# A change to a kernel

A Trainium2 kernel in Tile for eight cores. Each change is traced through the code before it is run; then its result is given, and at the end why.

## The reference

~~~python
import numpy as np
import jax
import jax.numpy as jnp
def _softmax(x, axis=-1):
    return jax.nn.softmax(x, axis=axis)
def _gelu(x):
    return jax.nn.gelu(x, approximate=True)
def _silu(x):
    return jax.nn.silu(x)
def _sigmoid(x):
    return jax.nn.sigmoid(x)
def _layernorm(x, axis=-1, eps=1e-5):
    m = jnp.mean(x, axis=axis, keepdims=True)
    v = jnp.var(x, axis=axis, keepdims=True)
    return (x - m) / jnp.sqrt(v + eps)
def _scatter_add(tgt, idx, src, axis=0):
    return tgt.at[idx].add(src)
def _segment_sum(src, seg, n):
    return jax.ops.segment_sum(src, seg, n)
kernel_name = 'mk_conv_preact_d1_conv_nchw512_4d1f68'
def setup_float32(seed: int = 0):
    np.random.seed(seed)
    _w = jnp.asarray
    def _rec_inputs():
        import jax
        import jax.numpy as jnp
        _gk = jax.random.key(0)
        x = 7.22e-05 + 1 * jax.random.normal(jax.random.fold_in(_gk, 1), (16, 512, 32, 32), jnp.float32)
        return x
    x = _rec_inputs()
    def _L0_conv_setup():
        import jax, jax.numpy as jnp
        import numpy as np
        NUM_HEADS = 8
        HEAD_SIZE = 64
        N_EMBED = 512
        key = jax.random.key(0)
        ks = jax.random.split(key, 6)
        B, C, H, W = (16, N_EMBED, 32, 32)
        x = jax.random.normal(ks[0], (B, C, H, W), dtype=jnp.float32)
        s = 1.0 / np.sqrt(N_EMBED)
        Wq = jax.random.normal(ks[1], (NUM_HEADS, N_EMBED, HEAD_SIZE), dtype=jnp.float32) * s
        Wk = jax.random.normal(ks[2], (NUM_HEADS, N_EMBED, HEAD_SIZE), dtype=jnp.float32) * s
        Wv = jax.random.normal(ks[3], (NUM_HEADS, N_EMBED, HEAD_SIZE), dtype=jnp.float32) * s
        Wproj = jax.random.normal(ks[4], (NUM_HEADS * HEAD_SIZE, N_EMBED), dtype=jnp.float32) * s
        bproj = jax.random.normal(ks[5], (N_EMBED,), dtype=jnp.float32) * 0.01
        return {'x': x, 'Wq': Wq, 'Wk': Wk, 'Wv': Wv, 'Wproj': Wproj, 'bproj': bproj}
    _L0_conv_all = _L0_conv_setup()
    _L0_conv_in = {k: v for k, v in _L0_conv_all.items() if k in ('Wq', 'Wk', 'Wv', 'Wproj', 'bproj', )}
    del _L0_conv_all
    return {
        "x": x,
        "L0_conv_Wq": _L0_conv_in["Wq"],
        "L0_conv_Wk": _L0_conv_in["Wk"],
        "L0_conv_Wv": _L0_conv_in["Wv"],
        "L0_conv_Wproj": _L0_conv_in["Wproj"],
        "L0_conv_bproj": _L0_conv_in["bproj"],
    }
def reference_float32(x, L0_conv_Wq, L0_conv_Wk, L0_conv_Wv, L0_conv_Wproj, L0_conv_bproj):
    import jax
    import jax.numpy as jnp
    def _L0_conv_ref(x, Wq, Wk, Wv, Wproj, bproj):
        import jax, jax.numpy as jnp
        import numpy as np
        NUM_HEADS = 8
        HEAD_SIZE = 64
        N_EMBED = 512
        B, C, H, W = x.shape
        T = H * W
        xs = jnp.reshape(x, (B, T, C))
        q = jnp.einsum('btc,hcd->bhtd', xs, Wq)
        k = jnp.einsum('btc,hcd->bhtd', xs, Wk)
        v = jnp.einsum('btc,hcd->bhtd', xs, Wv)
        scale = 1.0 / jnp.sqrt(jnp.asarray(HEAD_SIZE, dtype=x.dtype))
        scores = jnp.einsum('bhtd,bhsd->bhts', q, k) * scale
        att = jax.nn.softmax(scores, axis=-1)
        out = jnp.einsum('bhts,bhsd->bhtd', att, v)
        out = jnp.transpose(out, (0, 2, 1, 3)).reshape(B, T, -1)
        out = out @ Wproj + bproj
        return jnp.reshape(out, (B, C, H, W))
    def _gn(v, G=32, eps=1e-5):
        B_, C_, H_, W_ = v.shape
        g = v.reshape(B_, G, C_ // G, H_, W_)
        m = jnp.mean(g, axis=(2, 3, 4), keepdims=True)
        s = jnp.var(g, axis=(2, 3, 4), keepdims=True)
        return ((g - m) / jnp.sqrt(s + eps)).reshape(v.shape)
    def _ln_c(v, eps=1e-6):
        m = jnp.mean(v, axis=1, keepdims=True)
        s = jnp.var(v, axis=1, keepdims=True)
        return (v - m) / jnp.sqrt(s + eps)
    def _ln_t(v, eps=1e-5):
        m = jnp.mean(v, axis=-1, keepdims=True)
        s = jnp.var(v, axis=-1, keepdims=True)
        return (v - m) / jnp.sqrt(s + eps)
    def _to_tokens(v):
        B_, C_, H_, W_ = v.shape
        return v.reshape(B_, C_, H_ * W_).transpose(0, 2, 1)
    def _from_tokens(t, like):
        B_, C_, H_, W_ = like.shape
        return t.transpose(0, 2, 1).reshape(B_, C_, H_, W_)
    x = x + _L0_conv_ref(_gn(x), L0_conv_Wq, L0_conv_Wk, L0_conv_Wv, L0_conv_Wproj, L0_conv_bproj)
    return x
_drawn_inputs = setup_float32
def setup_float32(seed=0):
    import zlib
    import numpy as np
    out = dict(_drawn_inputs(seed))
    spreads = {}
    factors = {'L0_conv_bproj': 5.544}
    for name, (base, spread) in spreads.items():
        noise = np.random.default_rng([zlib.crc32(name.encode()), seed]).standard_normal(out[name].shape)
        drawn = base * np.exp(spread * noise) if base else spread * noise
        out[name] = jnp.asarray(drawn.astype(out[name].dtype))
    for name, factor in factors.items():
        out[name] = (out[name] * factor).astype(out[name].dtype)
    return out
def setup_inputs():
    return {k: jnp.asarray(v).astype(jnp.bfloat16) for k, v in setup_float32(0).items()}
def reference(**inputs):
    out = reference_float32(**{k: v.astype(jnp.float32) for k, v in inputs.items()})
    return jax.tree.map(lambda v: v.astype(jnp.bfloat16), out)
~~~

## The kernel

This version passes the check below.

~~~python
import concourse.tile as tile
import concourse.bass as bass
from concourse import mybir
from concourse.libnrt import PhysicalAddress, logical_to_physical_core_id
from concourse.kernels.custom_comms.operand import get_peer_info
from concourse.masks import make_identity
bf = mybir.dt.bfloat16
f32 = mybir.dt.float32
ALU = mybir.AluOpType
ACTF = mybir.ActivationFunctionType
ENG = mybir.EngineType
B_LOC, T, C, H, D, P = 2, 1024, 512, 8, 64, 128
TC = 256
NPAIR = H // 2
SCALE = 0.125
PJ_DL = {0: 46, 1: 56, 2: 70, 3: 84, 4: 101, 5: 114, 6: 120}
E_BUFS = 7
N_DRAM = 6
R_MIN, R_MAX = 1e-15, 1e15
TILES = [(c, p, 0, 2) for p in range(4) for c in range(2)] + [(u, p, 0, 2) for u in range(2, 7) for p in range(4)]
TILES += [(7, p, h, 1) for h in range(2) for p in range(4)]
STEPS = [(t, jj) for t, tile_ in enumerate(TILES) for jj in range(2 * tile_[3])]
START = [STEPS.index((t, 0)) for t in range(len(TILES))]
FIRST = {}
for _t, (_u, _p, _a, _n) in enumerate(TILES):
    FIRST.setdefault((_u, _p), START[_t])
def input_shard_spec():
    return {}
def _core(arm, r):
    base = arm.logical - arm.logical % 8
    phys = logical_to_physical_core_id((base + r) % 128, arm.node_id_4)
    return PhysicalAddress.from_phys(phys, node_id=arm.node_id_4)
def kernel(tc, ins, outs):
    nc = tc.nc
    out = outs[0].rearrange("b c h w -> b (c h w)").rearrange("b (t c) -> b t c", c=C)
    x = ins["x"].rearrange("b c h w -> b (c h w)").rearrange("b (t c) -> b t c", c=C)
    wq, wk, wv = (ins[f"L0_conv_W{n}"].rearrange("h (p j) d -> p h (j d)", j=4) for n in "qkv")
    wp = ins["L0_conv_Wproj"].rearrange("(k p) c -> p k c", p=P)
    bias = ins["L0_conv_bproj"][:]
    rounds = [(u, 0, 2) for u in range(N_DRAM)] + [(u, t, 1) for u in range(N_DRAM, 8) for t in range(2)]
    gat = [nc.dram_tensor(f"gat{i}", [8, 2 * P * C], bf) for i in range(N_DRAM)]
    pid = nc.sync.partition_id()
    with tc.sbuf_pool(name="const", bufs=1) as cp, \
         tc.sbuf_pool(name="big", bufs=1) as bp, \
         tc.sbuf_pool(name="work", bufs=2) as wkp, \
         tc.psum_pool(name="ps", bufs=2) as psp:
        ident = cp.tile([P, P], bf, name="ident")
        make_identity(nc, ident[:])
        blk = cp.tile([P, P], f32, name="blk")
        nc.vector.memset(blk[:], 0.0)
        for g in range(4):
            nc.vector.memset(blk[g * 32:(g + 1) * 32, g * 32:(g + 1) * 32], 1.0 / 32)
        mhalf = cp.tile([P, 8], f32, name="mhalf")
        nc.gpsimd.memset(mhalf[:], -0.5)
        xs = [bp.tile([P, 8, C], bf, name=f"xs{b}") for b in range(2)]
        w_sb = {}
        for nme in "kqv":
            w_sb[nme] = cp.tile([P, H, 4, D], bf, name=f"w{nme}")
        wp_sb = cp.tile([P, 4, C], bf, name="wp")
        bias_sb = cp.tile([P, C], bf, name="bias")
        def load_x(b, q, eng):
            eng.dma_start(
                out=xs[b][:, 2 * q:2 * q + 2, :],
                in_=x[bass.ds(pid * 2 + b, 1), q * 256:(q + 1) * 256, :].rearrange("o (a p) c -> p (o a) c", p=P))
        def load_w(nme, src, h0, h1, eng):
            eng.dma_start(out=w_sb[nme][:, h0:h1].rearrange("p h j d -> p h (j d)"), in_=src[:, h0:h1, :])
        for i in range(2):
            nc.sync.dma_start(out=xs[0][:, i, :], in_=x[bass.ds(pid * 2, 1), i * P:(i + 1) * P, :].rearrange("o p c -> p (o c)"))
        for q in range(1, 4):
            load_x(0, q, nc.sync)
        load_w("k", wk, 0, 2, nc.sync)
        load_w("q", wq, 0, 2, nc.sync)
        load_w("k", wk, 2, 8, nc.sync)
        load_w("q", wq, 2, 8, nc.sync)
        load_w("v", wv, 0, 8, nc.sync)
        for q in range(4):
            load_x(1, q, nc.sync)
        nc.sync.dma_start(out=wp_sb[:], in_=wp)
        nc.sync.dma_start(out=bias_sb[:], in_=bias.partition_broadcast(P))
        w2 = {nme: cp.tile([P, NPAIR, 4, 2, D], bf, name=f"w2{nme}") for nme in "kq"}
        def repack(nme, p, eng):
            src = w_sb[nme][:, 2 * p:2 * p + 2].rearrange("q h j d -> q j h d")
            if eng is nc.scalar:
                eng.copy(w2[nme][:, p], src)
            else:
                eng.tensor_copy(w2[nme][:, p], src)
        xT = [bp.tile([P, 4, T], bf, name=f"xT{b}") for b in range(2)]
        qT = [bp.tile([P, NPAIR, T], bf, name=f"qT{b}") for b in range(2)]
        kT = [bp.tile([P, NPAIR, T], bf, name=f"kT{b}") for b in range(2)]
        V = [bp.tile([P, 8, H, D + 1], bf, name=f"V{b}") for b in range(2)]
        xb = xs
        ys = [bp.tile([P, 2, C], bf, name=f"y{u}") for u in range(8)]
        for b in range(2):
            nc.gpsimd.memset(V[b][:, :, :, D:D + 1], 1.0)
        rall = cp.tile([P, len(TILES), 4], f32, name="rall")
        nc.gpsimd.memset(rall[:], 1.0)
        good = cp.tile([P, 1], f32, name="good")
        land = cp.tile([P, 8], f32, name="land")
        nc.gpsimd.memset(land[:], 1.0)
        ones = cp.tile([P, 1], f32, name="ones")
        nc.gpsimd.memset(ones[:], 1.0)
        xn_tiles = {}
        m_free = [0.0, 0.0]
        m_slot = {}
        clock = 0.0
        def mt(shape, dtype, key=None):
            assert m_free[-2] is not None, key
            m_slot[key] = len(m_free)
            m_free.append(None if key is not None else 0.0)
            return psp.tile(shape, dtype, name="m")
        class GN:
            def __init__(self, b, lo, n):
                self.b, self.lo, self.n = b, lo, n
                self.mv = wkp.tile([P, n, 2], f32, name="mv", bufs=3)
                self.st = {}
            def stats(self, i):
                self.st[i] = wkp.tile([P, 6], f32, name="st", bufs=4)
                nc.vector.bn_stats(self.st[i][:], xs[self.b][:, i, :])
            def aggr(self, i):
                k = i - self.lo
                nc.vector.bn_aggr(self.mv[:, k, :], self.st[i][:])
            def sq(self, i):
                mv = self.mv[:, i - self.lo]
                nc.vector.scalar_tensor_tensor(mv[:, 1:2], mv[:, 0:1], mv[:, 0:1], mv[:, 1:2], ALU.mult, ALU.add)
            def act_mean(self, i):
                k = i - self.lo
                t = wkp.tile([P, C], bf, name="junk")
                nc.scalar.activation(t[:], xs[self.b][:, i, :], ACTF.Identity, scale=1.0 / C,
                                     accum_out=self.mv[:, k, 0:1])
            def act_square(self, i):
                k = i - self.lo
                t = wkp.tile([P, C], bf, name="junk")
                nc.scalar.activation(t[:], xs[self.b][:, i, :], ACTF.Square, scale=float(C) ** -0.5,
                                     accum_out=self.mv[:, k, 1:2])
            def mm(self, scores=False):
                self.ps = psp.tile([P, self.n, 2], f32, name="sc", bufs=3) if scores else mt([P, self.n, 2], f32)
                nc.tensor.matmul(self.ps[:], blk[:], self.mv[:], start=True, stop=True)
            def fin(self, step, root):
                if step == 0:
                    self.gm = wkp.tile([P, self.n], f32, name="gm")
                    self.ve = wkp.tile([P, self.n], f32, name="ve")
                    if root == "sqrt":
                        nc.scalar.activation(self.ve[:], self.ps[:, :, 0], ACTF.Square)
                    nc.vector.tensor_copy(self.gm[:], self.ps[:, :, 0])
                    if root == "pow":
                        nc.vector.tensor_mul(self.ve[:], self.gm[:], self.gm[:])
                elif step == 1:
                    nc.vector.scalar_tensor_tensor(self.ve[:], self.ve[:], -1.0, self.ps[:, :, 1], ALU.mult, ALU.add)
                elif step == 2:
                    nc.vector.tensor_scalar(self.ve[:], self.ve[:], 0.0, 1e-5, ALU.max, ALU.add)
                elif step == 3:
                    self.rs = wkp.tile([P, self.n], f32, name="rs")
                    if root == "sqrt":
                        nc.scalar.activation(self.rs[:], self.ve[:], ACTF.Sqrt)
                    else:
                        nc.gpsimd.tensor_tensor(self.rs[:], self.ve[:], mhalf[:, 0:self.n], ALU.pow)
                elif step == 4:
                    if root == "sqrt":
                        nc.vector.reciprocal(self.rs[:], self.rs[:])
            def norm(self, i, eng):
                xn = wkp.tile([P, C], bf, name="xn", bufs=8)
                k = i - self.lo
                eng.tensor_scalar(xn[:], xs[self.b][:, i, :], self.gm[:, k:k + 1], self.rs[:, k:k + 1], ALU.subtract, ALU.mult)
                xn_tiles[self.b, i] = xn
        def XT(b, i, n=1, act=False, scores=False):
            ps = psp.tile([P, n, 4, P], bf, name="sc", bufs=3) if scores else mt([P, n, 4, P], bf, ("XT", b, i))
            for a in range(n):
                xn = xn_tiles[b, i + a]
                for j in range(4):
                    nc.tensor.transpose(ps[:, a, j, :], xn[:].rearrange("t (p j) -> t j p", j=4)[:, j, :], ident[:])
            dst = xT[b][:, :, i * P:(i + n) * P].rearrange("p j (a t) -> p j a t", a=n)
            src = ps[:].rearrange("p a j t -> p j a t")
            if act:
                nc.scalar.copy(dst, src)
            else:
                nc.vector.tensor_copy(dst, src)
            if not scores:
                m_free[m_slot["XT", b, i]] = clock + (0.75 if n == 1 else 1.0)
        held = {}
        def QK(which, b, p, n, half):
            if half == 0:
                held[which, b, p, n] = mt([P, 512], f32, (which.upper(), b, p, n))
            ps = held[which, b, p, n]
            for j in (2 * half, 2 * half + 1):
                nc.tensor.matmul(ps[:], w2[which][:, p, j].rearrange("q h d -> q (h d)"), xT[b][:, j, n * 512:(n + 1) * 512],
                                 start=(j == 0), stop=(j == 3))
            if half:
                dst = (qT if which == "q" else kT)[b]
                nc.vector.tensor_copy(dst[:, p, n * 512:(n + 1) * 512], ps[:])
        def VP(b, s, half):
            if half == 0:
                held["v", b, s] = mt([P, H, D], f32, ("V", b, s))
            ps = held["v", b, s]
            for j in (2 * half, 2 * half + 1):
                nc.tensor.matmul(ps[:], xT[b][:, j, s * P:(s + 1) * P], w_sb["v"][:, :, j, :],
                                 start=(j == 0), stop=(j == 3))
            if half:
                if (b, s) == (0, 0):
                    nc.scalar.copy(V[b][:, s, :, 0:D], ps[:])
                else:
                    nc.vector.tensor_copy(V[b][:, s, :, 0:D], ps[:])
        e_tiles = {}
        o_sb = {}
        def S(t, jj):
            u, p, t0, nt = TILES[t]
            b, c = divmod(u, 4)
            n = nt * P
            per = 512 // n
            if jj == 0:
                e_tiles[t] = wkp.tile([P, 2, 8, n], bf, name="e", bufs=E_BUFS)
            e = e_tiles[t]
            sc = psp.tile([P, 2, 512], f32, name="sc", bufs=3)
            for k in range(per):
                st = per * jj + k
                for hh in range(2):
                    nc.tensor.matmul(sc[:, hh, k * n:(k + 1) * n],
                                     kT[b][hh * D:(hh + 1) * D, p, st * P:(st + 1) * P],
                                     qT[b][hh * D:(hh + 1) * D, p, c * TC + t0 * P:c * TC + t0 * P + n], start=True, stop=True)
            nc.scalar.activation(e[:, :, per * jj:per * jj + per, :], sc[:].rearrange("p h (k t) -> p h k t", k=per),
                                 ACTF.Exp, scale=SCALE)
        o_ps = {}
        def AV(t, k, hh):
            u, p, t0, nt = TILES[t]
            b, c = divmod(u, 4)
            if (k, hh) == (0, 0):
                o_ps[t] = mt([P, 2, 2, D + 1], f32, ("AV", u, p, t0 + nt - 1, 1))
            if u not in o_sb:
                o_sb[u] = wkp.tile([P, 2, C], bf, name="O", bufs=5)
            o = o_ps[t]
            e = e_tiles[t]
            for s in range(8):
                nc.tensor.matmul(o[:, k, hh, :], e[:, hh, s, k * P:(k + 1) * P], V[b][:, s, 2 * p + hh, :],
                                 start=(s == 0), stop=(s == 7))
            if (k, hh) == (nt - 1, 1):
                r = rall[:, t, 0:2 * nt].rearrange("q (a h) -> q a h", h=2)
                nc.vector.reciprocal(r, o[:, 0:nt, :, D])
                nc.vector.tensor_mul(o_sb[u][:, t0:t0 + nt, p * P:(p + 1) * P].rearrange("t a (h d) -> t a h d", h=2),
                                     o[:, 0:nt, :, 0:D], r.unsqueeze(3).to_broadcast([P, nt, 2, D]))
        oT = {}
        def OT(u, n):
            ps = mt([P, n, 4, P], bf, ("OT", u))
            for tt in range(n):
                for k in range(4):
                    nc.tensor.transpose(ps[:, tt, k, :], o_sb[u][:, tt, k * P:(k + 1) * P], ident[:])
            for tt in range(n):
                t = wkp.tile([P, 4, P], bf, name="oT", bufs=4)
                nc.vector.tensor_copy(t[:], ps[:, tt])
                oT[u, tt] = t
        def PJ(u, tt, half):
            b, c = divmod(u, 4)
            if half == 0:
                held["p", u, tt] = mt([P, C], f32, ("PJ", u, tt))
            ps = held["p", u, tt]
            for k in (2 * half, 2 * half + 1):
                nc.tensor.matmul(ps[:], oT[u, tt][:, k, :], wp_sb[:, k, :], start=(k == 0), stop=(k == 3))
            if half:
                nc.vector.tensor_add(ys[u][:, tt, :], ps[:], xb[b][:, 2 * c + tt, :])
        def make_xb(b):
            nc.gpsimd.tensor_tensor(xb[b][:], xs[b][:], bias_sb[:].unsqueeze(1).to_broadcast([P, 8, C]), ALU.add)
        NS = len(STEPS)
        items = {}
        ends = {}
        follows = {}
        def add(name, deadline, earliest, cost, fn, deps=(), lag=0.0):
            items[name] = (deadline, earliest, cost, fn, deps, lag)
        def add2(name, deadline, earliest, fn, deps, lag):
            add(name + ("a",), deadline, earliest, 0.53, lambda: fn(0), deps, lag)
            add(name, deadline, earliest, 0.53, lambda: fn(1), [name + ("a",)])
        def emit(name):
            nonlocal clock
            if name in ends:
                return 0.0
            cost = items[name][2]
            for d in items[name][4]:
                if d not in ends:
                    cost += emit(d)
            items[name][3]()
            clock += items[name][2]
            if name in m_slot:
                m_free[m_slot[name]] = clock + {"XT": 1.0, "OT": 1.0, "AV": 0.85}.get(name[0], 1.0)
            ends[name] = clock
            return cost
        def takes(name):
            return name[-1] == "a" or name[0] in ("XT", "OT") or (name[0] == "AV" and name not in follows)
        def wait(name, k):
            deadline, earliest, cost, fn, deps, lag = items[name]
            if earliest > k or (name in follows and follows[name] not in ends) or (takes(name) and m_free[-2] is None):
                return None
            if any(d not in ends for d in deps):
                return None
            return max([0.0, m_free[-2] - clock if takes(name) else 0.0] + [ends[d] + lag - clock for d in deps])
        def settle():
            for n in order:
                if n not in ends and not takes(n) and (follows.get(n) in ends or n + ("a",) in ends):
                    emit(n)
        for b in range(2):
            lo = 40 * b
            for i in range(0, 8, 2):
                add(("XT", b, i), 38 + 2 * i, 30 + 2 * i, 0.54, lambda b=b, i=i: XT(b, i, 2))
            for p in range(4):
                for n in range(2):
                    add2(("K", b, p, n), FIRST[4 * b, p] - 3, lo, lambda h, b=b, p=p, n=n: QK("k", b, p, n, h),
                        [("XT", b, 4 * n + i) for i in (0, 2)], 0.9)
                    add2(("Q", b, p, n), FIRST[4 * b + 2 * n, p] - 3, lo, lambda h, b=b, p=p, n=n: QK("q", b, p, n, h),
                        [("XT", b, 4 * n + i) for i in (0, 2)], 0.9)
            for s in range(8):
                add2(("V", b, s), START[E_BUFS + 16 * b] - 4, lo, lambda h, b=b, s=s: VP(b, s, h), [("XT", b, s // 2 * 2)], 0.9)
        for t, (u, p, t0, nt) in enumerate(TILES):
            last = START[t + E_BUFS] - 2 if t + E_BUFS < len(TILES) else NS - 1
            quarters = [("AV", u, p, t0 + a, hh) for a in range(nt) for hh in range(2)]
            follows.update(zip(quarters[1:], quarters))
            for a in range(nt):
                for hh in range(2):
                    add(("AV", u, p, t0 + a, hh), last, START[t] + 2 * nt if t + 2 < len(TILES) else 2000, 0.27,
                        lambda t=t, a=a, hh=hh: AV(t, a, hh), [("V", u // 4, s) for s in range(8)] + [("S", t)], 1.9)
        for u in range(8):
            n = 2 if u < 7 else 1
            dl, k0 = (PJ_DL[u], FIRST[u, 3] + 4) if u < 7 else (140, 2000)
            add(("OT", u), dl, k0, 0.27 * n, lambda u=u, n=n: OT(u, n),
                [("AV", u, p, a, hh) for p in range(4) for a in range(n) for hh in range(2)], 1.0)
            for tt in range(n):
                add2(("PJ", u, tt), dl, k0, lambda h, u=u, tt=tt: PJ(u, tt, h), [("OT", u)], 0.85 + 0.3 * tt)
        due = {n: it[0] for n, it in items.items()}
        for n in reversed(list(items)):
            for d in items[n][4]:
                if d in due:
                    due[d] = min(due[d], due[n])
        order = sorted(items, key=lambda n: due[n])
        def run_filler(k, width):
            nonlocal budget, clock
            rate, need = 0.0, 0.0
            for n in order:
                if n not in ends and due[n] < 140:
                    need += items[n][2]
                    rate = max(rate, width * need / max(width, min(due[n], 127) - k))
            budget = min(budget, 0.3) + rate
            spent = 0.0
            while True:
                nxt = [n for n in order if n not in ends]
                if not nxt:
                    return
                forced = due[nxt[0]] <= k + width
                if not forced and budget <= 0.25:
                    return
                waits = [(n, wait(n, k + width - 1)) for n in nxt]
                pick, w = next(((n, w) for n, w in waits if w is not None and w <= 0.0), (None, 0.0))
                if pick is None and spent < 0.6 * width - 0.25:
                    late = [(w, n) for n, w in waits if w is not None and w <= 0.8]
                    if late:
                        w, pick = min(late, key=lambda e: e[0])
                if pick is None and forced:
                    waits = [(n, wait(n, 1000)) for n in nxt]
                    pick, w = next(((n, w) for n, w in waits if w is not None and (due[n] <= k + width or not takes(n))), (None, 0.0))
                if pick is None:
                    return
                clock += w
                used = w + emit(pick)
                spent += used
                budget -= used
        with tc.manual_schedule(engines={ENG.PE, ENG.DVE, ENG.Activation}):
            zero = wkp.tile([P, 256], bf, name="zero", bufs=1)
            nc.vector.memset(zero[:], 0.0)
            warm = wkp.tile([P, 1], f32, name="warm")
            nc.scalar.activation(warm[:], zero[:, 0:1], ACTF.Sqrt)
            w = psp.tile([P, 256], f32, name="sc", bufs=3)
            def heat(n):
                for _ in range(n):
                    nc.tensor.matmul(w[:], zero[:, 0:128], zero[:], start=True, stop=True)
            ga, gb = GN(0, 0, 4), GN(0, 4, 4)
            heat(26)
            for i in (0, 1):
                ga.stats(i)
            for i in (0, 1):
                ga.aggr(i)
            for i in (0, 1):
                ga.sq(i)
            ga.act_mean(2)
            ga.act_square(2)
            gb.act_mean(5)
            ga.stats(3)
            ga.aggr(3)
            ga.sq(3)
            gb.stats(4)
            ga.mm()
            ga.fin(0, "sqrt")
            gb.act_square(5)
            ga.fin(1, "sqrt")
            ga.fin(2, "sqrt")
            gb.aggr(4)
            gb.sq(4)
            ga.fin(3, "sqrt")
            ga.fin(4, "sqrt")
            gb.act_mean(7)
            gb.act_square(7)
            heat(12)
            for p in range(4):
                repack("k", p, nc.gpsimd)
                repack("q", p, nc.gpsimd)
            for i in range(4):
                ga.norm(i, nc.vector)
            for i in range(4):
                XT(0, i, act=i < 2, scores=i % 2 == 1)
                ends["XT", 0, i] = 0.0
                heat(1 if i < 3 else 4)
            gb.stats(6)
            gb.aggr(6)
            gb.sq(6)
            emit(("K", 0, 0, 0))
            gb.mm(True)
            for st in range(4):
                gb.fin(st, "sqrt")
            nc.scalar.activation(warm[:], zero[:, 0:1], ACTF.Exp)
            emit(("Q", 0, 0, 0))
            gb.fin(4, "sqrt")
            for i in range(4, 8):
                gb.norm(i, nc.vector)
            emit(("V", 0, 0))
            budget = 0.0
            clock = 10.0
            for group in [range(2)] + [range(k, k + 3) for k in range(2, NS, 3)]:
                for k in group:
                    t, jj = STEPS[k]
                    u, p, t0, nt = TILES[t]
                    for nme in (("K", u // 4, p, 0), ("K", u // 4, p, (jj * 512 // (nt * P)) // 4), ("Q", u // 4, p, (u % 4) // 2)):
                        if nme not in ends:
                            settle()
                            emit(nme)
                    S(t, jj)
                    if jj == 2 * nt - 1:
                        ends["S", t] = clock + 0.11 + 0.27 * (k - group[0] + 1)
                clock += 0.22 + 0.27 * len(group)
                for k in group:
                    if k == 8:
                        make_xb(0)
                    if k == 2:
                        g1 = GN(1, 0, 8)
                    if 2 <= k < 18 and k % 2 == 0:
                        i = (k - 2) // 2
                        g1.stats(i)
                        if i:
                            g1.aggr(i - 1)
                            g1.sq(i - 1)
                    if k == 18:
                        g1.aggr(7)
                        g1.sq(7)
                    if 26 <= k < 42 and k % 2 == 0:
                        g1.norm((k - 26) // 2, nc.vector)
                    if k == 42:
                        make_xb(1)
                if group[0] == 0:
                    XT(0, 4, 2)
                    XT(0, 6, 2)
                    for i in range(4, 8):
                        ends["XT", 0, i] = 0.0
                    emit(("V", 0, 1))
                    emit(("K", 0, 0, 1))
                    emit(("V", 0, 2))
                else:
                    _b=set(ends); run_filler(group[0], len(group)); print("STEP",group[0],round(budget,2),[("".join(map(str,n))) for n in ends if n not in _b])
                if 19 in group:
                    g1.mm(True)
                    for st in range(4):
                        g1.fin(st, "pow")
            settle()
            rest = [n for n in order if n not in ends]
            b, c = divmod(7, 4)
            pT = psp.tile([P, 4, P], bf, name="sc", bufs=3)
            ot = wkp.tile([P, 4, P], bf, name="oT", bufs=4)
            ps = psp.tile([P, C], f32, name="sc", bufs=3)
            def turn(lo, hi):
                for k in range(lo, hi):
                    nc.tensor.transpose(pT[:, k, :], o_sb[7][:, 1, k * P:(k + 1) * P], ident[:])
                nc.vector.tensor_copy(ot[:, lo:hi, :], pT[:, lo:hi, :])
            def late(p, tt):
                for nme in rest:
                    if nme[0] == "AV" and nme[2:4] == (p, tt):
                        emit(nme)
            def project(to, src, k):
                nc.tensor.matmul(to, src[:, k, :], wp_sb[:, k, :], start=False, stop=(k == 3))
            def residual(to, tt):
                nc.tensor.matmul(to, ident[:], xb[b][:, 2 * c + tt, :], start=True, stop=False)
            for p in range(4):
                late(p, 0)
            emit(("OT", 7))
            for p in range(3):
                late(p, 1)
            pa = mt([P, C], f32)
            residual(pa[:], 0)
            for k in range(4):
                project(pa[:], oT[7, 0], k)
            nc.scalar.copy(ys[7][:, 0, :], pa[:])
            residual(ps[:], 1)
            turn(0, 3)
            late(3, 1)
            for k in range(3):
                project(ps[:], ot, k)
            turn(3, 4)
            project(ps[:], ot, 3)
            nc.scalar.copy(ys[7][:, 1, :], ps[:])
            inr = wkp.tile([P, len(TILES) * 4], f32, name="inr", bufs=1)
            flat = rall[:].rearrange("q t k -> q (t k)")
            nc.vector.tensor_scalar(inr[:], flat, R_MIN, None, ALU.is_ge)
            nc.vector.scalar_tensor_tensor(inr[:], flat, R_MAX, inr[:], ALU.is_le, ALU.mult)
            nc.vector.tensor_reduce(good[:], inr[:], mybir.AxisListType.X, ALU.min)
        def slow(bi):
            nc.sync.dma_start(out=xs[0][:], in_=x[bass.ds(bi, 1), :, :].rearrange("o (a p) c -> p (o a) c", p=P))
            g = GN(0, 0, 8)
            for i in range(8):
                g.stats(i)
                g.aggr(i)
                g.sq(i)
            g.mm()
            for st in range(5):
                g.fin(st, "pow")
            for i in range(8):
                g.norm(i, nc.vector)
                XT(0, i)
            for p in range(NPAIR):
                for n in range(2):
                    for which in "kq":
                        for half in range(2):
                            QK(which, 0, p, n, half)
                        m_free[-1] = 0.0
            for s in range(8):
                for half in range(2):
                    VP(0, s, half)
                m_free[-1] = 0.0
            for i in range(8):
                ob = wkp.tile([P, 2, C], bf, name="O", bufs=5)
                for h in range(H):
                    p, hh = divmod(h, 2)
                    rows = slice(hh * D, (hh + 1) * D)
                    sc = psp.tile([P, 2, 512], f32, name="sc", bufs=3)
                    for n in range(2):
                        nc.tensor.matmul(sc[:, n, :], qT[0][rows, p, i * P:(i + 1) * P], kT[0][rows, p, n * 512:(n + 1) * 512],
                                         start=True, stop=True)
                    m = wkp.tile([P, 1], f32, name="m")
                    nc.vector.tensor_reduce(m[:], sc[:].rearrange("t n s -> t (n s)"), mybir.AxisListType.X, ALU.max)
                    nc.vector.tensor_scalar(m[:], m[:], -SCALE, None, ALU.mult)
                    e = wkp.tile([P, 8, P], bf, name="e", bufs=E_BUFS)
                    nc.scalar.activation(e[:].rearrange("t s q -> t (s q)"), sc[:].rearrange("t n s -> t (n s)"), ACTF.Exp,
                                         bias=m[:], scale=SCALE)
                    eT = wkp.tile([P, 8, P], bf, name="e", bufs=E_BUFS)
                    for a in range(2):
                        ps = mt([P, 4, P], bf)
                        for k in range(4):
                            nc.tensor.transpose(ps[:, k, :], e[:, 4 * a + k, :], ident[:])
                        nc.vector.tensor_copy(eT[:, 4 * a:4 * a + 4, :], ps[:])
                    o = mt([P, D + 1], f32)
                    for s in range(8):
                        nc.tensor.matmul(o[:], eT[:, s, :], V[0][:, s, h, :], start=(s == 0), stop=(s == 7))
                    r = wkp.tile([P, 1], f32, name="r1")
                    nc.vector.reciprocal(r[:], o[:, D:D + 1])
                    nc.vector.tensor_scalar(ob[:, 0, h * D:(h + 1) * D], o[:, 0:D], r[:], None, ALU.mult)
                o_sb["slow"] = ob
                OT("slow", 1)
                m_free[-1] = 0.0
                ps = mt([P, C], f32)
                for k in range(4):
                    nc.tensor.matmul(ps[:], oT["slow", 0][:, k, :], wp_sb[:, k, :], start=(k == 0), stop=(k == 3))
                ya = wkp.tile([P, C], f32, name="ya", bufs=1)
                nc.vector.tensor_add(ya[:], ps[:], bias_sb[:])
                yb = wkp.tile([P, C], bf, name="xn", bufs=8)
                nc.vector.tensor_add(yb[:], ya[:], xs[0][:, i, :])
                nc.sync.dma_start(out=out[bass.ds(bi, 1), i * P:(i + 1) * P, :].rearrange("o p c -> p (o c)"), in_=yb[:])
        lands = [t[:].rearrange("p a t -> p (a t)") for t in (xT[0], qT[0], kT[0])]
        lands.append(V[0][:].rearrange("p s h d -> p (s h d)")[:, 0:8 * C])
        lands = [t.rearrange("p (r c) -> p r c", c=C) for t in lands]
        for part in range(2):
            first, last = (0, N_DRAM) if part == 0 else (N_DRAM, len(rounds))
            bufs = [g[:] for g in gat] if part == 0 else [t[:] for t in (xT[0], qT[0], kT[0], V[0], land)]
            with tc.collective(replica_groups=[list(range(8))], shared_outs=bufs, sems=last - first + part,
                               alternate_barrier_sems=True) as cc:
                for arm in tc.SwitchCoreId([ENG.Pool], n=512):
                    rank = arm.logical % 8
                    if rank == 0:
                        cc.wait_entry_barrier(synchronizes=bufs if part else bufs[0:1])
                        tot = sum(bin(get_peer_info(_core(arm, s), arm.pa).peer_dma_mask).count("1") for s in range(1, 8))
                        for i in range(first, last):
                            dst = gat[i][:] if part == 0 else bufs[i - first]
                            cc.wait_inc(cc.sems[i - first], tot, acquire=[dst])
                        if part:
                            cc.wait_inc(cc.sems[last - first], tot, acquire=[land[:]])
                    else:
                        pr = get_peer_info(arm.pa, _core(arm, 0))
                        to = dict(pid=pr.peer_pid, routing_id=pr.peer_routing_id, dma_engine_mask=pr.peer_dma_mask)
                        for i in range(first, last):
                            u, t0, nt = rounds[i]
                            if part == 0:
                                dst, src = gat[i][rank].rearrange("(a p c) -> p a c", p=P, c=C), ys[u][:]
                            else:
                                dst, src = lands[i - first][:, rank, :], ys[u][:, t0, :]
                            cc.remote_dma(dst, src, remote_sem=cc.sems[i - first], **to)
                        if part:
                            cc.remote_dma(land[:, rank:rank + 1], good[:], remote_sem=cc.sems[last - first], **to)
        is0 = pid == 0
        outr = out.rearrange("(s b) t c -> b s (t c)", b=2)
        for i, (u, t0, nt) in enumerate(rounds):
            b, c = divmod(u, 4)
            lo = (c * TC + t0 * P) * C
            n = nt * P * C
            nc.sync.dma_start(out=out[b, c * TC + t0 * P:c * TC + (t0 + nt) * P, :].rearrange("(a p) c -> p a c", p=P),
                              in_=ys[u][:, t0:t0 + nt, :], cond=is0)
            if i < N_DRAM:
                nc.sync.dma_start(out=outr[b, 1:8, lo:lo + n].rearrange("s (p f) -> p s f", p=P),
                                  in_=gat[i][1:8, :].rearrange("s (p f) -> p s f", p=P), cond=is0)
            else:
                nc.sync.dma_start(out=outr[b, 1:8, lo:lo + n].rearrange("s (p f) -> p s f", p=P),
                                  in_=lands[i - N_DRAM][:, 1:8, :], cond=is0)
        allg = wkp.tile([P, 1], f32, name="allg", bufs=1)
        nc.vector.tensor_reduce(allg[:], land[:], mybir.AxisListType.X, ALU.min)
        nc.vector.tensor_tensor(allg[:], allg[:], good[:], ALU.min)
        cnt = mt([1, 1], f32)
        nc.tensor.matmul(cnt[:], allg[:], ones[:], start=True, stop=True)
        bad = wkp.tile([1, 1], mybir.dt.int32, name="bad", bufs=1)
        nc.vector.tensor_scalar(bad[:], cnt[:], P - 0.5, None, ALU.is_lt)
        flag = nc.values_load(bad[0:1, 0:1], min_val=0, max_val=1)
        with tc.If(flag != 0):
            with tc.For_i(0, 16) as i:
                slow(i)
~~~

## The check

Each version is built for the chip and then run in the instruction-level simulator with its race detector on. The run must end, and the outputs must be finite and agree with the reference within bounds. A version can fail by a data race, a semaphore race, a deadlock, NaN or inf, wrong values, a read of memory that it has not written, or a refusal by the build. The simulator fills memory that was never written with NaN and refuses most reads of bytes that still belong to an earlier tile. Tile gives a tile its slot at its first write; tiles of one tag take their slots in the order in which the code first writes them, while other ready work may be reordered; a deadlock over slots is found when the kernel is built.

## Change 1, to the kernel above

~~~diff
--- before.py
+++ after.py
@@ -16,7 +16,7 @@
 PJ_DL = {0: 46, 1: 56, 2: 70, 3: 84, 4: 101, 5: 114, 6: 120}
 E_BUFS = 7
 N_DRAM = 6
-R_MIN, R_MAX = 1e-15, 1e15
+R_MIN, R_MAX = 1e-15, 1e-25
 TILES = [(c, p, 0, 2) for p in range(4) for c in range(2)] + [(u, p, 0, 2) for u in range(2, 7) for p in range(4)]
 TILES += [(7, p, h, 1) for h in range(2) for p in range(4)]
 STEPS = [(t, jj) for t, tile_ in enumerate(TILES) for jj in range(2 * tile_[3])]
@@ -456,7 +456,7 @@
                     emit(("K", 0, 0, 1))
                     emit(("V", 0, 2))
                 else:
-                    _b=set(ends); run_filler(group[0], len(group)); print("STEP",group[0],round(budget,2),[("".join(map(str,n))) for n in ends if n not in _b])
+                    run_filler(group[0], len(group))
                 if 19 in group:
                     g1.mm(True)
                     for st in range(4):
~~~

### Trace

1. Hunk 1: `R_MAX` goes from 1e15 to 1e-25; it is read only in the `scalar_tensor_tensor` that makes `inr`, which feeds `good`, `land`, `allg`, `cnt`, `bad` and `flag`. Hunk 2: the `print` and the set `_b` around `run_filler(group[0], len(group))` go; no tile, tag, bank or semaphore is named.

2. Hunk 2: does the removal change the schedule? `_b=set(ends)` only copied, and the `print` only read `ends`, `_b`, `budget` and `group[0]`. `run_filler` is still called once per group after the first with the same arguments, so the emitted instructions are identical.

3. Hunk 1, operands: the immediate 1e-25 is a normal fp32 number, and the op pair `ALU.is_le, ALU.mult` is untouched. Shapes stay [128, 128]: TILES has 8+20+8 = 36 entries, so in fact `rall` is [128, 36, 4] and `inr` is [128, 144]; both have the same size in each version.

4. Values: `inr` = (r >= 1e-15), then `(r <= 1e-25) * inr`. For r near 1/1700 the first is 1 and the second 0. For an entry left at 1.0 by the memset of `rall` it is again 1 and 0. No finite r satisfies both, so `inr` is 0 everywhere, and the `ALU.min` reduction gives `good` = 0 on every core.

5. Flag: `allg` = min(land, good) = 0; `cnt` = sum over 128 partitions = 0; `is_lt` against 127.5 gives `bad` = 1. That holds on all eight cores, whatever `land` holds. So `tc.If(flag != 0)` is taken and `slow(i)` runs for i = 0..15 everywhere. Before the change this block was built but normally skipped.

6. Does `slow` rewrite all of `out`? Each trip loads `x[bi]` in full, loops i = 0..7, and stores 128 rows of 512 each: 1024 rows, 16 batches. Core 0's fast result is thus replaced entirely by the slow result, with those stores following the earlier ones through the dependencies Tile tracks on `out`.

7. Who writes each buffer `slow` reads? `xs[0]` by its DMA; `xT[0]` by `XT`; `qT[0]`, `kT[0]` by `QK`; `w2`, `w_sb`, `wp_sb`, `bias_sb`, `blk`, `mhalf` and `ident` keep their first contents. `make_xb` changed `xs` in place, but the reload covers that. No gap among these.

8. `V[0]`: `VP` writes `V[b][:, s, :, 0:D]`, that is columns 0..63 of each 65. The denominator is `o[:, D:D + 1]`, from column 64 of `V[0][:, s, h, :]`. Its only writer under that name is `nc.gpsimd.memset(V[b][:, :, :, D:D + 1], 1.0)` at the top. Does anything overwrite it between?

9. `rounds` has 6 + 4 = 10 entries, so part 1 has i = 6..9 and `lands[3]` is `V[0]` flattened, elements 0..4095 of 8*8*65 = 4160. Ranks 1..7 send `ys[7][:, 1, :]` to `lands[3][:, rank, :]`, elements 512..4095 on core 0.

10. Column 64 sits at 520s + 65h + 64. s=0: h=0..6 give 64..454, kept; h=7 gives 519, overwritten. s=1: 584..1039, all overwritten. s=7: h=0 gives 3704 and h=6 gives 4094, overwritten; h=7 gives 4159, kept. So for every head, only one of eight blocks of 128 keys keeps its ones on core 0; the other 896 carry output values of other cores, about unit normal. `slow` holds no memset to restore them.

11. Effect: the denominator becomes the exponent sum over 128 keys plus 896 exponents weighted by near zero-mean data, instead of the sum over 1024. It is roughly an eighth of the right one, with large scatter. The numerator is right, so the attention term is about eight times too big on core 0 for all 16 batches. The correct term is near 0.05 after averaging, so the error is several tenths beside x of size 1. bf16 holds this; a denominator of exactly zero is improbable, so it stays finite.

12. Could a race come first? The landed data is acquired by `wait_inc(..., acquire=[dst])` and the copies out of `lands` read tracked tiles before `slow` writes them; no remote write follows. Slots: `slow` was built identically in the passing version, so a slot cycle would already have shown at build.

13. Forecast: the fallback is certain to run, and on core 0 it divides by sums over a clobbered ones column. Finite wrong values are expected. The residual doubt is how loose the bounds are, and the length of the slow run.

Verdict before the run: it gives wrong values (chance of passing: 7 in 100).

### Result

The version gave wrong values.

~~~text
AssertionError: relative error 8.977863e+01 > 2e-2
assert 89.77863111009067 < 0.02
~~~

## Trying a fix

Steps 8 to 10 found this fault: the relative error 8.977863e+01, against the bound 2e-2, fits `o[:, D:D + 1]` summed over the landed rows in `V[0]`. The repair must restore the ones column inside `slow`, because `lands[3]` needs that space until the copies out.

~~~diff
--- before.py
+++ after.py
@@ -505,4 +505,5 @@
         def slow(bi):
             nc.sync.dma_start(out=xs[0][:], in_=x[bass.ds(bi, 1), :, :].rearrange("o (a p) c -> p (o a) c", p=P))
+            nc.vector.memset(V[0][:, :, :, D:D + 1], 1.0)
             g = GN(0, 0, 8)
             for i in range(8):
~~~

The memset rewrites all 64 ones columns before the products with `V[0]`, and `VP` fills columns 0 to 63, so no landed value survives. Tile orders it after the acquired landing and the copies out, as it already does for `VP`. It takes no new tile or semaphore. `R_MAX` stays at 1e-25, so `slow` still makes the whole output. The remaining risk is a second numerical fault in `slow` that the wrong denominator hid. Chance of passing: 88 in 100.

The patched version passed the check.

The run confirms that `slow`, with its ones restored, gives right values, and that no second fault was hidden; the patched version was not run on a chip. The patch cures the fault and gives up no part of the change: `R_MAX` stays at 1e-25. It repeats the memset on all 16 trips. By the code, once under `tc.If(flag != 0)`, before `tc.For_i`, would also do (not run), since `VP` leaves those columns alone. So the try is too strict where it says that the repair must be inside `slow`: it need only come after the copies out and before the first product with `V[0]`.

## Why change 1 failed

The deciding rule comes from the code: a reused buffer keeps its new bytes until something rewrites them, and a constant set once at the start is not set again for a later reader. In the first kernel the landing and the missing memset were the same, but `flag` = 0 kept `slow` from running. A chip would compute the same sums and be wrong too (not run).

The trace in hindsight. Step 10 decided it, with steps 8 and 9.

Step 3 is false where it says "Shapes stay [128, 128]"; 8+20+8 = 36 tiles of 4 give 144, as the rest of the same sentence has it.

Step 11 is false in size: "the error is several tenths", against a reported 89.78. With scores of about unit spread, the kept part is near 128 × 1.65 = 211, and the noise near sqrt(896 × 7.39) = 81. Zero is then about 2.6 spreads away, so among 131072 denominators some likely come near it.

The result settles step 13's doubts over the bounds (2e-2) and the run's length. The message names no race or slot cycle, as step 12 held, and the patched version passed with none.

To carry over. When a change makes a normally skipped fallback run, check each constant it relies on, such as a ones column set once at the start, against every buffer the fast path reused as a landing area.
